# A change to a kernel

A Trainium2 kernel in raw Bass. Each change is traced through the code before it is run; then its result is given, and at the end why.

## The inputs

From the reference program:

~~~python
kernel_name = 'mk_sandwich_d4_jaxref_r4_51ba25'
~~~

The reference program's inputs, by name, type and shape:

~~~text
L0_attn_x: float32 [4, 1024, 256]
L0_attn_w_q: float32 [256, 256]
L0_attn_w_k: float32 [256, 256]
L0_attn_w_v: float32 [256, 256]
L0_attn_w_o: float32 [256, 256]
L0_ffn_W: float32 [256, 256]
L0_ffn_b: float32 [256]
L0_ffn_lora_down: float32 [4, 100]
L0_ffn_lora_up: float32 [50, 4]
L0_ffn_down_aux: float32 [100, 256]
L0_ffn_up_aux: float32 [256, 50]
L1_attn_Wq: float32 [256, 256]
L1_attn_bq: float32 [256]
L1_attn_Wk: float32 [256, 32]
L1_attn_bk: float32 [32]
L1_attn_Wv: float32 [256, 32]
L1_attn_bv: float32 [32]
L1_attn_Wo: float32 [256, 256]
L1_attn_bo: float32 [256]
L1_ffn_gate_w: float32 [256, 16]
L1_ffn_gate_b: float32 [16]
L1_ffn_shared_wg: float32 [256, 128]
L1_ffn_shared_wu: float32 [256, 128]
L1_ffn_shared_wd: float32 [128, 256]
L1_ffn_experts_wg: float32 [16, 256, 128]
L1_ffn_experts_wu: float32 [16, 256, 128]
L1_ffn_experts_wd: float32 [16, 128, 256]
L2_attn_in_proj_w: float32 [1024, 256]
L2_attn_conv_w: float32 [512, 1, 4]
L2_attn_conv_b: float32 [512]
L2_attn_x_proj_w: float32 [96, 512]
L2_attn_dt_proj_w: float32 [512, 64]
L2_attn_dt_proj_b: float32 [512]
L2_attn_A_log: float32 [512, 16]
L2_attn_D: float32 [512]
L2_attn_out_proj_w: float32 [256, 512]
L2_ffn_w1_w: float32 [1024, 256]
L2_ffn_w1_s: float32 [1024]
L2_ffn_w2_w: float32 [1024, 256]
L2_ffn_w2_s: float32 [1024]
L2_ffn_h1_w: float32 [1024, 1024]
L2_ffn_h1_s: float32 [1024]
L2_ffn_h2_w: float32 [1024, 1024]
L2_ffn_h2_s: float32 [1024]
L2_ffn_w3_w: float32 [256, 1024]
L2_ffn_w3_s: float32 [256]
L3_attn_Wq: float32 [256, 256]
L3_attn_Wk: float32 [256, 256]
L3_attn_Wv: float32 [256, 256]
L3_attn_Wo: float32 [256, 256]
L3_attn_rel_emb: float32 [32, 16]
L3_ffn_W1: float32 [1024, 256]
L3_ffn_b1: float32 [1024]
L3_ffn_W2: float32 [256, 1024]
L3_ffn_b2: float32 [256]
~~~

## The kernel

This version passes the check below. Parts that the changes do not touch are left out, as marked.

~~~python
from contextlib import ExitStack
import numpy as np
import concourse.bass as bass
from concourse import mybir
F32 = mybir.dt.float32
BF16 = mybir.dt.bfloat16
I32 = mybir.dt.int32
U32 = mybir.dt.uint32
ALU = mybir.AluOpType
ACT = mybir.ActivationFunctionType
AX = mybir.AxisListType.X
P = 128
# ... lines 13 to 17 left out
TB = BT * P
NB = TILES // BT
# ... lines 20 to 26 left out
def wait(eng, sem, value):
    if not isinstance(value, int) or value > 0:
        eng.wait_ge(sem, value)
# ... lines 30 to 37 left out
class Chip:
    def __init__(self, nc, ctx):
# ... lines 40 to 49 left out
        self.psum = ctx.enter_context(nc.psum_tensor("banks", [P, 8, 512], F32))
# ... lines 51 to 56 left out
    def sem(self, name):
        self.sems.append(self.nc.alloc_semaphore(f"{self.name}_{name}"))
        return self.sems[-1]
# ... lines 60 to 62 left out
        for sem in self.sems:
# ... lines 64 to 106 left out
class PreNorm:
# ... lines 108 to 150 left out
    def scalar(self, act, n, parity, used, count):
        wait(act, self.turned, n + 1)
        wait(act, used, count)
        self.nc.scalar.copy(self.xt[:, parity], self.chip.psum[:, 0:KC, :]).then_inc(self.xt_ready, 1)
class PostNorm:
    def __init__(self, chip, s, bank, source=None, banks=()):
# ... lines 157 to 160 left out
        self.outs = [chip.psum[:, i:i + 2, :].rearrange("p b (k d) -> p (b k) d", d=D) for i in banks] \
# ... lines 162 to 208 left out
def projection(chip, name, weight, bias=None, source=None, lora=None, turned=False, ahead=None, head=None, following=None):
# ... lines 210 to 212 left out
    with ExitStack() as ctx:
# ... lines 214 to 232 left out
        if lora:
# ... lines 234 to 238 left out
            m1, m2 = s.sb("m1", [rank, D]), s.sb("m2", [ud, D])
# ... lines 240 to 259 left out
        def _(pe):
            def turn(n):
                if not own_norm:
                    rows = source[:, n * BT:(n + 1) * BT, :]
                elif n == 0:
# ... lines 265 to 278 left out
            if lora:
# ... lines 280 to 285 left out
                for c in range(KC):
                    last = nc.tensor.matmul(chip.psum[:, 6 + c, 0:D], m2[:, c * P:(c + 1) * P], lx[:],
# ... lines 288 to 308 left out
        def _(v):
# ... lines 310 to 333 left out
            if lora:
                for i, (t, bank) in enumerate(((m1, 4), (m2, 5))):
# ... lines 336 to 386 left out
        def _(act):
            def copy(n):
                wait(act, turned_in, n + 1)
                wait(act, projected, n - 1)
                nc.scalar.copy(xt[:, n % 2], chip.psum[:, 0:KC, :]).then_inc(xt_ready, 1)
# ... lines 392 to 399 left out
            copy(0)
            if own_norm:
                pre_apply(1)
            for n in range(NB):
                if n + 1 < NB:
                    copy(n + 1)
# ... lines 406 to 447 left out
def attention_inputs(chip, name, wq, wk, wv, scratch, v_sb, stacks, rope=None, scale=1.0, key_rows=None,
                     x_in=None):
    nc = chip.nc
    with ExitStack() as ctx:
# ... lines 452 to 468 left out
        banks = [chip.psum[:, 2:4, :], chip.psum[:, 4:6, :]]
# ... lines 470 to 508 left out
        def _(pe):
            pre.tensor(pe, 0)
            pe.wait_ge(loaded, 16 * (5 if rope else 7))
            def step(n, parity):
                wait(pe, pre.xt_ready, n + 1)
                xt = pre.xt[:, parity]
                for j, done in ((0, q_done), (1, k_done)):
                    wait(pe, used[j] if rope else rested[j], n)
                    for m in range(KC):
                        for c in range(KC):
                            last = nc.tensor.matmul(banks[j][:, m, :], w[:, j, c, m * P:(m + 1) * P],
# ... lines 520 to 531 left out
        def _(act):
            def high(n, j):
                wait(act, stored[j], n * stores)
                if rope:
                    wait(act, rotated[j], n + 1)
                    last = nc.scalar.copy(parts[j][:, 0], flat(value[j][:]))
                else:
                    wait(act, (q_done, k_done)[j], n + 1)
                    last = nc.scalar.activation(parts[j][:, 0], flat(banks[j]), ACT.Copy, scale=scale if j == 0 else 1.0)
                last.then_inc(high_cut[j], 1)
            def middle(n, j):
                wait(act, rested[j], n + 1)
                nc.scalar.copy(parts[j][:, 1], rest[j][:]).then_inc(middle_cut[j], 1)
            pre.scalar(act, 0, 0, v_done, 0)
            def step(n, parity):
# ... lines 547 to 556 left out
                nc.scalar.copy(v_sb[:, bass.ds(n * BT, BT), :, 0:HD],
# ... lines 558 to 585 left out
        def _(v):
            def multiply(n, parity, j):
                wait(v, (q_done, k_done)[j], n + 1)
                cs, sn = (t[:, parity * TB:(parity + 1) * TB] for t in (cos, sin))
                re, im = banks[j][:, 0, :], banks[j][:, 1, :]
# ... lines 591 to 594 left out
            def keep_rest(n, j):
# ... lines 596 to 598 left out
                else:
                    last = nc.vector.scalar_tensor_tensor(out=rest[j][:], in0=flat(banks[j]),
# ... lines 601 to 631 left out
def attention_core(chip, name, stacks, v_sb, y, scale):
# ... lines 633 to 647 left out
    with ExitStack() as ctx:
# ... lines 649 to 671 left out
        S2_BANK = [slot % 3 for slot in range(15)] + [1]
# ... lines 673 to 709 left out
        def tile(it, m, slot, passes):
            if slot % 2 or ("b" if slot >= NEXT else "a") not in passes:
                return None
            ahead = 2 if slot >= NEXT else 1
            return it + ahead, (m + ahead) % PERIOD, (slot - NEXT) // 2 % QT
        @block.sync
        def _(sp):
# ... lines 717 to 720 left out
            def load_bias(head, parity):
# ... lines 722 to 726 left out
                elif head >= 2:
# ... lines 728 to 745 left out
        def _(pe):
# ... lines 747 to 760 left out
            def pass2(item, b, t, half):
                slot = 2 * t + half
                if slot == 0:
# ... lines 764 to 766 left out
                wait(pe, s2_used, item * 2 * QT + slot - S2_LAST[slot] + 1)
                scores = s2[S2_BANK[slot]]
# ... lines 769 to 790 left out
            def step(it, m, passes):
                late = None
                for slot in range(16):
                    if late:
                        pass1(*late)
                    if "2" in passes:
                        pass2(it, m, slot // 2, slot % 2)
                    job, late = tile(it, m, slot, passes), None
                    if slot in PV_SLOTS and "3" in passes:
                        for kt in range(2):
                            pass3(it - 1, (m - 1) % PERIOD, 2 * PV_SLOTS.index(slot) + kt)
                        late = job
                    elif job:
# ... lines 804 to 806 left out
        def _(v):
# ... lines 808 to 833 left out
            def step(it, m, passes):
                for slot in range(16):
                    if slot == 2 * NEXT and "a" in passes:
                        turn_maximum(it + 1, (m + 1) % PERIOD)
                    if slot == PV_SLOTS[-1] and "3" in passes:
                        turn(it - 1, (m - 1) % PERIOD)
                    job = tile(it, m, slot, passes)
# ... lines 841 to 886 left out
        def _(act):
            def exponential(item, b, t, half):
                slot = 2 * t + half
                scores = s2[S2_BANK[slot]]
                if slot == 0:
                    wait(act, pv_done, item - 1)
                wait(act, s2_ready, item * 2 * QT + slot + 1)
                nc.scalar.activation(columns(probs[b % 2][:, t, :], half * 512, (half + 1) * 512), scores, ACT.Exp,
                                     scale=scale).then_inc(s2_used, 1)
            def step(it, m, passes):
                for slot in range(16):
                    if "2" in passes:
                        exponential(it, m, slot // 2, slot % 2)
# ... lines 900 to 920 left out
def ternary_mlp(chip, name, weights, head, x_out):
# ... lines 922 to 928 left out
    with ExitStack() as ctx:
# ... lines 930 to 1102 left out
        def _(act):
            def x_first(n):
                wait(act, turned, n + 1)
                wait(act, hid_ready, (n - 1) * HT)
                nc.scalar.copy(x_part(n, 0), turn_banks).then_inc(x_high, 1)
            def x_second(n):
                wait(act, x_rested, n + 1)
                nc.scalar.copy(x_part(n, 1), x_rest[:]).then_inc(x_middle, 1)
# ... lines 1111 to 1116 left out
            def h_first(i):
                wait(act, hid_used, 2 * i + 2)
                wait(act, projected, i // HP - 1)
                nc.scalar.copy(h_part(i, 0), h_pair(i)).then_inc(h_high, 1)
            def h_second(i):
                wait(act, h_rested, i + 1)
                nc.scalar.copy(h_part(i, 1), h_rest[:, i % 2]).then_inc(h_middle, 1)
# ... lines 1124 to 1201 left out
def mixture(chip, name, gate_w, gate_b, w_up, wd, counts, ids, x_rows, y_rows, norms, following):
# ... lines 1203 to 1212 left out
    with ExitStack() as ctx:
# ... lines 1214 to 1229 left out
        both, run = s.sb("both", [P, experts, TILES]), s.sb("run", [P, experts, TILES])
# ... lines 1231 to 1396 left out
        def _(act):
            def copy_xt(n):
                act.wait_ge(turned, n + 1)
                nc.scalar.copy(xt[:, :, n * TB:(n + 1) * TB], PS[:, 2 * (n % 2):2 * (n % 2) + 2, :]).then_inc(xt_ready, 1)
# ... lines 1401 to 1424 left out
            def copy_block(b):
                act.wait_ge(b_turned, b + 1)
                wait(act, b_up, b - 1)
                nc.scalar.copy(cols[:, b % 2].rearrange("p c n -> p (c n)"), PS[:, 2 + b % 2, 0:D]).then_inc(b_cols, 1)
# ... lines 1429 to 1645 left out
class LocalStacks:
    CT = 2
# ... lines 1648 to 1691 left out
def windowed_inputs(chip, name, w_in, b_in, k_bias, v_bias, scratch, k_scratch, v_scratch, window, stacks, masks, head):
# ... lines 1693 to 1695 left out
    with ExitStack() as ctx:
# ... lines 1697 to 1799 left out
        def _(act):
            pre.scalar(act, 0, 0, kv_done, 0)
            act.wait_ge(loaded, 64)
            def step(n, parity):
# ... lines 1804 to 1812 left out
                nc.scalar.copy(q_parts[:, 0], q_flat).then_inc(q_high, 1)
# ... lines 1814 to 1819 left out
                nc.scalar.copy(v_f[:, parity], v_bank).then_inc(v_ready, 1)
                wait(act, q_rested, n + 1)
                nc.scalar.copy(q_parts[:, 1], q_rest[:]).then_inc(q_middle, 1)
                wait(act, k_used, n + 1)
                wait(act, k_stored, n * 48)
                nc.scalar.copy(k_parts[:, 0], k_f[:]).then_inc(k_high, 1)
                wait(act, k_rested, n + 1)
                nc.scalar.copy(k_parts[:, 1], k_rest[:]).then_inc(k_middle, 1)
# ... lines 1828 to 1850 left out
def windowed_core(chip, name, stacks, y, window):
# ... lines 1852 to 1858 left out
    CT = stacks.CT
# ... lines 1860 to 1865 left out
    with ExitStack() as ctx:
# ... lines 1867 to 1901 left out
        def _(pe):
# ... lines 1903 to 1926 left out
            def pass2(chunk, u):
                item, g, b, t0 = place(chunk)
                unit = chunk * 4 + u
                if u == 0:
                    pe.wait_ge(row_ready[chunk % 2], 64 * (chunk // 2 + 1))
                wait(pe, s2_used, unit - 1)
                at = t0 * P + u * QB
                scores = s2[unit % 2].rearrange("p (h q) -> p h q", q=QB)
# ... lines 1935 to 2035 left out
        def _(act):
# ... lines 2037 to 2040 left out
            for unit in range(CHUNKS * 4):
                pair = unit // 2
                chunk = unit // 4 + SLOTS - 1
                if unit % 4 == 0 and LOADED < chunk < CHUNKS:
                    ask(chunk)
                if unit % 2 == 0:
                    wait(act, pv_done, pair - 1)
                act.wait_ge(s2_ready, unit + 1)
                nc.scalar.activation(probs[pair % 2][:, unit % 2].rearrange("p h q -> p (h q)"), s2[unit % 2], ACT.Exp)\
                    .then_inc(s2_used, 1)
FUSED = {
    "y": 7,
    "post": 8,
    "pre_l": 15,
# ... lines 2055 to 2061 left out
    "skip": [21, 26],
    "xt": 27,
    "x": [30, 33, 37, 39],
    "xs": [35, 38, 40, 46],
    "gelu": [32, 35, 38, 42, 44, 47, 49, 50, 58, 59, 61, 62, 63, 5, 11, 11],
    "xp": 49,
    "gated": [46, 63],
    "post_stats": 5,
    "pre_l_stats": 9,
    "pre_stats": 12,
    "remainder": [56, 12],
    "step_size": [60, 20],
    "scale_out": [14, 14],
    "post_l_stats": 16,
    "up": [17, 17, 18, 19, 20, 21, 21, 23],
    "conv": [30, 32, 37, 42],
    "post_pow": 4,
    "residual": 4,
    "pre_l_pow": 6,
    "pre_pow": 7,
    "post_l_pow": 10,
    "residual_l": 11,
    "stream": [0, 6, 15, 15, 21, 21, 22, 22, 24, 27, 32, 33, 37, 46, 48, 50, 53, 56, 58, 58, 59, 62],
    "bc_store": 46,
    "bc_wait": 53,
    "turn": 0,
    "in": [1, 2, 3, 4],
    "bias_load": 8,
    "bias_tables": 30,
    "bias_store": 50,
    "bias_pe": [2, 5],
    "xp_pe": 7,
    "dt_pe": 8,
}
def scan_and_mlp(chip, name, a, m, pre, bias):
    nc = chip.nc
    inner, states = a["log"].shape[1] * P, a["log"].shape[2]
    CT = inner // P
    rank = a["w_dt"].shape[0]
    TAPS = a["taps"].shape[2]
    HT = m["scales"].shape[2]
    UNITS = states * CT
    HALF = UNITS // 2
    PAIRS = UNITS // 2
    ADDS = PAIRS - CT // 2 - 1
    LAG = 3
    MAIN = 2 * HT - LAG
    AT = FUSED
    LOADS = UNITS // 2
    WR, BR, DR, CR, LB = 4, 4, 4, 4, 4
    DA, H = 4, 6
    with ExitStack() as ctx:
        s = Scope(nc, ctx, name)
        w_in, w_x = s.sb("w_in", [P, KC, 2 * inner]), s.sb("w_x", [P, CT, rank + 2 * states])
        w_dt, w_out = s.sb("w_dt", [rank, inner]), s.sb("w_out", [P, CT, D])
        taps, conv_b, dt_b, skip = (s.sb(n, [P, CT] + x) for n, x in
                                    (("taps", [TAPS]), ("conv_b", []), ("dt_b", []), ("skip", [])))
        decay = s.sb("decay", [P, CT, states])
        xc = s.sb("xc", [P, CT, TAPS - 1 + TB])
        zs = s.sb("zs", [P, CT, TB])
        xs = [s.sb(f"xs{i}", [P, CT, TB]) for i in range(2)]
        dt, u = s.sb("dt", [P, CT, TB]), s.sb("u", [P, CT, TB])
        x_dbl = s.sb("x_dbl", [rank + 2 * states, TB])
        bc = s.sb("bc", [P, BR, 2, TB])
        dbx, hc, ys = s.sb("dbx", [P, DR, TB]), s.sb("hc", [P, CR, TB]), s.sb("ys", [P, CT, TB])
        carry = s.sb("carry", [P, states, CT])
        rows, xt, xtl = s.sb("rows", [P, BT, D]), s.sb("xt", [P, KC, TB]), s.sb("xtl", [P, KC, TB])
        ha, hb = s.sb("ha", [P, HT, TB]), s.sb("hb", [P, HT, TB])
        ring = s.sb("ring", [P, WR, HT * P])
        sc, so = s.sb("sc", [P, 4, HT]), s.sb("so", [P, D])
        ea, eb = ys, s.sb("eb", [P, 2, TB])
        scaled = hb[:, 0:2, :].rearrange("p b (k d) -> p (b k) d", d=D)
        gate = hb[:, 4:6, :]
        post = ScaledNorm(chip, s, "post")
        pre_l, post_l = ScaledNorm(chip, s, "pre_l"), ScaledNorm(chip, s, "post_l")
        first_loaded, xc_cleared = s.sem("first_loaded"), s.sem("xc_cleared")
        loaded, decay_ready, decay_exp = s.sem("loaded"), s.sem("decay_ready"), s.sem("decay_exp")
        filled = [s.sem(f"filled{i}") for i in range(LB)]
        taken = [s.sem(f"taken{i}") for i in range(LB)]
        weight_loaded = [s.sem(f"weight_loaded{i}") for i in range(WR)]
        bc_loaded = [s.sem(f"bc_loaded{i}") for i in range(BR)]
        bc_stored = s.sem("bc_stored")
        rows_ready, rows_l_ready = s.sem("rows_ready"), s.sem("rows_l_ready")
        post_ready, post_l_ready = s.sem("post_ready"), s.sem("post_l_ready")
        added, added_l = s.sem("added"), s.sem("added_l")
        tap_done, conv_ready, xc_kept = s.sem("tap_done"), s.sem("conv_ready"), s.sem("xc_kept")
        skip_done = s.sem("skip_done")
        abs_done = s.sem("abs_done")
        exp_ready, one_ready, ln_ready = s.sem("exp_ready"), s.sem("one_ready"), s.sem("ln_ready")
        dt_ready, u_ready = s.sem("dt_ready"), s.sem("u_ready")
        softened = s.sem("softened")
        da_ready, dbx_ready, h_ready, hc_ready = (s.sem(n) for n in ("da_ready", "dbx_ready", "h_ready", "hc_ready"))
        add_done, y_ready = s.sem("add_done"), s.sem("y_ready")
        bc_rows = nc.dram_tensor(f"{name}_bc_rows", (NB, 2, states, TB), F32).ap()
        banks = chip.psum
        groups = [f"turn0.{c}" for c in range(KC)] + [f"in0.{i}" for i in range(CT)] + ["xp0", "dt0.0", "dt0.1"]
        for n in range(NB + 2):
            b, b2, more = n - 1, n - 2, n + 1 < NB
            groups += [f"hid{b2}.{MAIN}"] if b2 >= 0 else []
            groups += [f"y{b}.{i}" for i in range(2) if 0 <= b < NB]
            groups += [f"hid{b2}.{q}" for q in range(MAIN + 1, 2 * HT) if b2 >= 0]
            groups += [f"z{n}.{i}" for i in range(CT) if n < NB]
            groups += [f"dt{n}.{i}" for i in (2, 3) if n < NB]
            groups += [f"out{b2}.{i}" for i in range(2) if b2 >= 0]
            groups += [f"turn_l{b}.{c}" for c in range(KC) if 0 <= b < NB]
            groups += [f"{k}{b}.{j}" for j in range(HT) for k in ("gate", "up") if 0 <= b < NB]
            for q in range(MAIN):
                groups += [f"turn{n + 1}.{c}" for c in range(KC) if q == AT["turn"] and more]
                groups += [f"in{n + 1}.{AT['in'].index(q)}"] if q in AT["in"] and more else []
                groups += [f"xp{n + 1}"] if q == AT["xp_pe"] and more else []
                groups += [f"dt{n + 1}.{i}" for i in (0, 1) if q == AT["dt_pe"] and more]
                groups += [f"hid{b}.{q}"] if 0 <= b < NB else []
        place = {g: (i % LB, i // LB + 1) for i, g in enumerate(groups)}
        weights, last_user = [], []
        for n in range(1, NB + 2):
            b, b2 = n - 1, n - 2
            if b2 >= 0:
                for q in range(MAIN, 2 * HT):
                    weights.append((b2, HT // 2 + q))
                    last_user.append(f"hid{b2}.{q}")
                for i in range(2):
                    weights.append((b2, HT // 2 + 2 * HT + i))
                    last_user.append(f"out{b2}.1")
            if b < NB:
                for i in range(HT // 2):
                    weights.append((b, i))
                    last_user.append(f"up{b}.{2 * i + 1}")
                for q in range(MAIN):
                    weights.append((b, HT // 2 + q))
                    last_user.append(f"hid{b}.{q}")
        weight_at = {w: i for i, w in enumerate(weights)}
        def bank_for(pe, group):
            bank, use = place[group]
            wait(pe, taken[bank], use - 1)
            return bank
        def full(eng, group):
            bank, use = place[group]
            eng.wait_ge(filled[bank], use)
            return bank
        def moved(eng, group):
            bank, use = place[group]
            eng.wait_ge(taken[bank], use)
        def weight_for(pe, b, i):
            w = weight_at[b, i]
            pe.wait_ge(weight_loaded[w % WR], 16 * (w // WR + 1))
            return ring[:, w % WR, :]
        def unit(k):
            mh, r = divmod(k, HALF)
            st, m2 = divmod(r, 2)
            return st, 2 * mh + m2, m2
        def sums_to(n, k):
            if k < 0:
                return sums_to(n - 1, k + UNITS) if n else 0
            mh, r = divmod(k, HALF)
            return n * ADDS + min(mh * (HALF // 2 - 1) + r // 2, ADDS)
        def tokens(n):
            return chip.x[:, n * BT:(n + 1) * BT, :]
        rel_emb, onehot, sides_in, table, bands, far = bias
        buckets = rel_emb.shape[0]
        emb, emb_rows = zs[0:buckets, 0, 0:32], zs[0:buckets, 1, 0:P]
        hot = bc[0:buckets].rearrange("p a b t -> p (a b t)")
        vals, near_rest, far_rest, far_parts = hc[:, 0:2], hc[:, 2], hc[:, 3, 0:2], hc[:, 3, 8:14]
        near, far_cut = dbx[:].bitcast(BF16)[:, 0:3, 0:TB], dbx[:].bitcast(BF16)[:, 3, 0:6]
        sides, side, far_rows = (t[:].bitcast(BF16) for t in (ys, dt, u))
        lo, hi = SEQ - P - REACH, SEQ + P + REACH
        bias_loaded, spread = s.sem("bias_loaded"), s.sem("spread")
        made, far_made = s.sem("made"), s.sem("far_made")
        vals_ready, near_ready, far_ready = s.sem("vals_ready"), s.sem("near_ready"), s.sem("far_ready")
        block = ctx.enter_context(nc.Block())
        @block.sync
        def _(sp):
            for t, src in ((w_in, a["w_in"].rearrange("(c p) n -> p c n", p=P)), (taps, a["taps"]),
                           (conv_b, a["conv_b"])):
                sp.dma_start(t[:], src).then_inc(first_loaded, 16)
            for t, src in ((w_x, a["w_x"].rearrange("(c p) n -> p c n", p=P)), (w_dt, a["w_dt"]),
                           (dt_b, a["dt_b"]), (decay, a["log"]),
                           (w_out, a["w_out"].rearrange("(c p) n -> p c n", p=P)), (skip, a["skip"]),
                           (sc, m["scales"]),
                           (so, bass.AP(tensor=m["s3"].tensor, offset=0, ap=[[0, P], [1, D]]))):
                sp.dma_start(t[:], src).then_inc(loaded, 16)
            issued = 0
            def weights_to(end):
                nonlocal issued
                while issued < min(end, len(weights)):
                    if issued >= WR:
                        full(sp, last_user[issued - WR])
                    sp.dma_start(ring[:, issued % WR, :], m["stream"][weights[issued][1]])\
                        .then_inc(weight_loaded[issued % WR], 16)
                    issued += 1
            def bc_load(n, i):
# ... lines 2252 to 2260 left out
            def load_bias():
                sp.wait_ge(y_ready, 2 * NB)
                sp.wait_ge(dbx_ready, NB * PAIRS)
                sp.wait_ge(da_ready, NB * UNITS)
# ... lines 2265 to 2284 left out
            for n in range(NB + 1):
# ... lines 2286 to 2288 left out
                for k in range(UNITS):
                    if k % 2 == 0 and n < NB:
# ... lines 2291 to 2293 left out
                        elif more:
# ... lines 2295 to 2309 left out
        def _(g):
            nc.gpsimd.memset(xc[:, :, 0:TAPS - 1], 0.0).then_inc(xc_cleared, 1)
            def pair_product(n, i):
# ... lines 2313 to 2316 left out
                wait(g, h_ready, n * UNITS + 2 * i - DR + 2)
# ... lines 2318 to 2321 left out
            def pair_sum(n, i):
                mh, st = divmod(i, HALF // 2)
                if st and i < PAIRS - 1:
                    wait(g, hc_ready, n * UNITS + 2 * i + 2)
                    wait(g, add_done, sums_to(n, 2 * i - 1))
                    at = 2 * i % CR
                    nc.gpsimd.tensor_tensor(ys[:, 2 * mh:2 * mh + 2], ys[:, 2 * mh:2 * mh + 2], hc[:, at:at + 2], ALU.add)\
                        .then_inc(add_done, 1)
            def residual(n):
                wait(g, post_ready, n + 1)
                nc.gpsimd.tensor_tensor(tokens(n), tokens(n), rows[:], ALU.add).then_inc(added, 1)
            def residual_l(n):
                wait(g, post_l_ready, n + 1)
                nc.gpsimd.tensor_tensor(tokens(n), tokens(n), scaled, ALU.add).then_inc(added_l, 1)
            for n in range(NB + 2):
                b, b2 = n - 1, n - 2
                for i in range(PAIRS):
                    if i == 1 and n < NB:
                        wait(g, y_ready, 2 * n)
                    if i == AT["remainder"][1] // 2 + 2 and n < NB:
                        g.wait_ge(softened, 2 * n + 2)
                    if i == AT["step_size"][1] // 2 + 2 and n < NB:
                        g.wait_ge(u_ready, 2 * n + 2)
                    if i == AT["gated"][0] // 2 + 2 and n < NB:
                        g.wait_ge(y_ready, 2 * n + 1)
                    if i == AT["remainder"][0] // 2 + 2 and n + 1 < NB:
                        g.wait_ge(softened, 2 * n + 3)
                    if n < NB:
                        pair_product(n, i)
                    if i < 2 and 0 <= b < NB:
                        pair_sum(b, PAIRS - 2 + i)
                    if i >= 2 and n < NB:
                        pair_sum(n, i - 2)
                    if i == AT["post_pow"] and 0 <= b < NB:
                        post.gpsimd(g, b)
                    if i == AT["residual"] and 0 <= b < NB:
                        residual(b)
                    if i == AT["pre_l_pow"] and 0 <= b < NB:
                        pre_l.gpsimd(g, b)
                    if i == AT["pre_pow"] and n + 1 < NB:
                        pre.gpsimd(g, n + 1)
                    if i == AT["post_l_pow"] and b2 >= 0:
                        post_l.gpsimd(g, b2)
                    if i == AT["residual_l"] and b2 >= 0:
                        residual_l(b2)
        @block.tensor
        def _(pe):
            def turn(src, c, group):
                bank = bank_for(pe, group)
                for k in range(BT):
                    last = nc.tensor.transpose(banks[:, bank, k * P:(k + 1) * P],
                                               src[:, k, c * P:(c + 1) * P], chip.ident[:])
                last.then_inc(filled[bank], 1)
            def turn_rows(n, c):
                pe.wait_ge(rows_ready, n + 1)
                turn(rows, c, f"turn{n}.{c}")
            def project_x(n, i):
                bank = bank_for(pe, f"in{n}.{i}")
                for c in range(KC):
                    moved(pe, f"turn{n}.{c}")
                    last = nc.tensor.matmul(banks[:, bank, :], w_in[:, c, i * P:(i + 1) * P], xt[:, c, :],
                                            start=(c == 0), stop=(c == KC - 1))
                last.then_inc(filled[bank], 1)
            def project_z(n, i):
                bank = bank_for(pe, f"z{n}.{i}")
                for c in range(KC):
                    last = nc.tensor.matmul(banks[:, bank, :], w_in[:, c, inner + i * P:inner + (i + 1) * P],
                                            xt[:, c, :], start=(c == 0), stop=(c == KC - 1))
                last.then_inc(filled[bank], 1)
            def project_dbl(n):
                bank = bank_for(pe, f"xp{n}")
                for i in range(CT):
                    moved(pe, f"in{n}.{i}")
                    last = nc.tensor.matmul(banks[0:rank + 2 * states, bank, :], w_x[:, i, :], xs[n % 2][:, i, :],
                                            start=(i == 0), stop=(i == CT - 1))
                last.then_inc(filled[bank], 1)
            def project_dt(n, i):
                moved(pe, f"xp{n}")
                bank = bank_for(pe, f"dt{n}.{i}")
                nc.tensor.matmul(banks[:, bank, :], w_dt[:, i * P:(i + 1) * P], x_dbl[0:rank, :],
                                 start=True, stop=True).then_inc(filled[bank], 1)
            def outputs(n, i):
                pe.wait_ge(y_ready, 2 * (n + 1))
                bank = bank_for(pe, f"y{n}.{i}")
                for k in range(2):
                    t = 2 * i + k
                    for c in range(CT):
                        last = nc.tensor.matmul(banks[:, bank, k * D:(k + 1) * D], xs[n % 2][:, c, t * P:(t + 1) * P],
                                                w_out[:, c, :], start=(c == 0), stop=(c == CT - 1))
                last.then_inc(filled[bank], 1)
            def mlp_out(b, i):
                bank = bank_for(pe, f"out{b}.{i}")
                wo = [weight_for(pe, b, HT // 2 + 2 * HT + j) for j in range(2)]
                for k in range(2):
                    t = 2 * i + k
                    for j in range(HT):
                        moved(pe, f"hid{b}.{HT + j}")
                        at = (j % 4) * D
                        last = nc.tensor.matmul(banks[:, bank, k * D:(k + 1) * D], ha[:, j, t * P:(t + 1) * P],
                                                wo[j // 4][:, at:at + D], start=(j == 0), stop=(j == HT - 1))
                last.then_inc(filled[bank], 1)
            def pair(b, j):
                w = weight_for(pe, b, j // 2)
                for i, kind in enumerate(("gate", "up")):
                    bank = bank_for(pe, f"{kind}{b}.{j}")
                    for c in range(KC):
                        moved(pe, f"turn_l{b}.{c}")
                        at = ((j % 2 * 2 + i) * KC + c) * P
                        last = nc.tensor.matmul(banks[:, bank, :], w[:, at:at + P], xtl[:, c, :],
                                                start=(c == 0), stop=(c == KC - 1))
                    last.then_inc(filled[bank], 1)
            def hidden(b, q):
# ... lines 2434 to 2436 left out
                for c in range(HT):
# ... lines 2438 to 2441 left out
                    last = nc.tensor.matmul(banks[:, bank, :], w[:, c * P:(c + 1) * P], src[:, c, :],
                                            start=(c == 0), stop=(c == HT - 1))
                last.then_inc(filled[bank], 1)
            def bias_values():
                pe.wait_ge(bias_loaded, 48)
                for j in range(2):
                    for i in range(4):
                        at = (4 * j + i) * TB
                        last = nc.tensor.matmul(banks[i * 32:(i + 1) * 32, DA + j, :], emb, hot[:, at:at + TB],
                                                start=True, stop=True)
                    last.then_inc(made, 1)
            def far_values():
                pe.wait_ge(spread, 1)
                for i, at in enumerate((0, 2 * SEQ - 2)):
                    last = nc.tensor.matmul(banks[:, H, i:i + 1], emb_rows, hot[:, at:at + 1], start=True, stop=True)
# ... lines 2457 to 2503 left out
                    if n == NB and q == AT["bias_pe"][1]:
                        far_values()
                    if 0 <= b < NB:
                        hidden(b, q)
        @block.scalar
        def _(act):
            def take(group, out, kind=ACT.Copy, **scale):
                bank = full(act, group)
                nc.scalar.activation(out, banks[0:out.shape[0], bank, :], kind, **scale).then_inc(taken[bank], 1)
            def take_turned(n, c):
                if n:
                    full(act, f"z{n - 1}.{CT - 1}")
                take(f"turn{n}.{c}", xt[:, c, :])
            def take_x(n, i):
                wait(act, xc_kept, n)
                bank = full(act, f"in{n}.{i}")
                nc.scalar.activation(xc[:, i, TAPS - 1:], banks[:, bank, :], ACT.Copy)
                nc.scalar.activation(banks[:, bank, :], banks[:, bank, :], ACT.Identity, scale=taps[:, i, TAPS - 1:TAPS],
                                     bias=conv_b[:, i:i + 1]).then_inc(tap_done, 1)
            def silu_x(n, i):
                act.wait_ge(conv_ready, n * CT + i + 1)
                bank = place[f"in{n}.{i}"][0]
                nc.scalar.activation(xs[n % 2][:, i, :], banks[:, bank, :], ACT.Silu).then_inc(taken[bank], 1)
            def scale_skip(n, half):
                act.wait_ge(u_ready, 2 * n + half + 1)
                for i in (2 * half, 2 * half + 1):
                    nc.scalar.activation(xs[n % 2][:, i, :], xs[n % 2][:, i, :], ACT.Copy, scale=skip[:, i:i + 1])\
                        .then_inc(skip_done, 1)
            def exponential(n, k):
                st, mt, m2 = unit(k)
                act.wait_ge(dt_ready, 2 * n + 1 + k // HALF)
                wait(act, h_ready, n * UNITS + k - 1)
                nc.scalar.activation(banks[:, DA + m2, :], dt[:, mt], ACT.Exp, scale=decay[:, mt, st:st + 1])\
                    .then_inc(da_ready, 1)
            def gelu(b, q):
                if q == 0:
                    wait(act, added_l, b)
                i, j = divmod(q, HT)
                take(f"hid{b}.{q}", (hb, ha)[i][:, j, :], ACT.Gelu, scale=sc[:, 2 + i, j:j + 1])
            def silu_gate(b, j):
                if j >= 2:
                    moved(act, f"up{b}.{j - 2}")
                take(f"gate{b}.{j}", gate[:, j % 2, :], ACT.Silu, scale=sc[:, 0, j:j + 1])
            def soften(n, half):
                at = slice(2 * half, 2 * half + 2)
                wait(act, y_ready, 2 * n - 1 + half)
                for i in (2 * half, 2 * half + 1):
                    bank = full(act, f"dt{n}.{i}")
                    nc.scalar.activation(ea[:, i, :], banks[:, bank, :], ACT.Abs, bias=dt_b[:, i:i + 1])\
                        .then_inc(abs_done, 1)
                    nc.scalar.activation(u[:, i, :], banks[:, bank, :], ACT.Relu, bias=dt_b[:, i:i + 1])\
                        .then_inc(taken[bank], 1)
                act.wait_ge(abs_done, n * CT + 2 * half + 2)
                nc.scalar.activation(ea[:, at], ea[:, at], ACT.Exp, scale=-1.0).then_inc(exp_ready, 1)
                act.wait_ge(exp_ready, 2 * n + half + 1)
                nc.scalar.activation(eb[:], ea[:, at], ACT.Identity, bias=1.0).then_inc(one_ready, 1)
            def logarithm(n, half):
                act.wait_ge(one_ready, 2 * n + half + 1)
                nc.scalar.activation(dt[:, 2 * half:2 * half + 2], eb[:], ACT.Ln).then_inc(ln_ready, 1)
            pre.scalar(act, 0, lambda k: tokens(0)[:, k, :], lambda k: rows[:, k, :]).then_inc(rows_ready, 1)
            for c in range(KC):
                take_turned(0, c)
            act.wait_ge(first_loaded, 16 * 3)
            for i in range(CT):
                take_x(0, i)
            for i in range(CT):
                silu_x(0, i)
            take("xp0", x_dbl[:])
            act.wait_ge(decay_ready, 1)
            nc.scalar.activation(decay[:], decay[:], ACT.Exp).then_inc(decay_exp, 1)
            act.wait_ge(loaded, 16 * 8)
            soften(0, 0)
            logarithm(0, 0)
            for n in range(NB + 2):
                b, b2, more = n - 1, n - 2, n + 1 < NB
                have = 0 <= b < NB
                for k in range(UNITS):
                    if n < NB:
                        exponential(n, k)
                    for q in range(MAIN, 2 * HT):
                        if k == AT["gelu"][q] and b2 >= 0:
                            gelu(b2, q)
                    if k == AT["y"] and have:
                        for i in range(2):
                            take(f"y{b}.{i}", rows[:, 2 * i:2 * i + 2, :].rearrange("p k d -> p (k d)"))
                    if k == AT["post"] and have:
                        post.scalar(act, b, lambda t: rows[:, t, :], lambda t: rows[:, t, :]).then_inc(post_ready, 1)
                    if k == AT["pre_l"] and have:
                        wait(act, added, n)
                        pre_l.scalar(act, b, lambda t: tokens(b)[:, t, :], lambda t: rows[:, t, :])\
                            .then_inc(rows_l_ready, 1)
                    if k == AT["z"] and n < NB:
                        wait(act, y_ready, 2 * n)
                        for i in range(CT):
                            take(f"z{n}.{i}", zs[:, i, :], ACT.Silu)
                    if k == AT["soften"][1] and n < NB:
                        soften(n, 1)
                    if k == AT["log"][1] and n < NB:
                        logarithm(n, 1)
                    if k == AT["turn_l"] and have:
                        for c in range(KC):
                            take(f"turn_l{b}.{c}", xtl[:, c, :])
                    if k == AT["post_l"] and b2 >= 0:
                        post_l.scalar(act, b2, lambda t: scaled[:, t, :], lambda t: scaled[:, t, :])\
                            .then_inc(post_l_ready, 1)
                    for j in range(HT):
                        if k == AT["gate"][j] and have:
                            silu_gate(b, j)
                    if k == AT["pre"] and more:
                        if have:
                            full(act, f"turn_l{b}.{KC - 1}")
                        pre.scalar(act, n + 1, lambda t: tokens(n + 1)[:, t, :], lambda t: rows[:, t, :])\
                            .then_inc(rows_ready, 1)
                    for half in range(2):
                        if k == AT["skip"][half] and n < NB:
                            scale_skip(n, half)
                    if k == AT["xt"] and more:
                        for c in range(KC):
                            take_turned(n + 1, c)
                    for i in range(CT):
                        if k == AT["x"][i] and more:
                            take_x(n + 1, i)
# ... lines 2626 to 2628 left out
                    for q in range(MAIN):
                        if k == AT["gelu"][q] and have:
# ... lines 2631 to 2638 left out
        def _(v):
            def gated(n, half):
# ... lines 2641 to 2643 left out
                if half:
                    v.wait_ge(hc_ready, (n + 1) * UNITS)
                    last = (UNITS - 2) % CR
                    nc.vector.tensor_tensor(mine[:, at], mine[:, at], hc[:, last:last + 2], ALU.add)
                    v.drain()
                v.wait_ge(add_done, sums_to(n, (half + 1) * HALF) if not half else (n + 1) * ADDS)
# ... lines 2650 to 2652 left out
                nc.vector.tensor_tensor(mine[:, at], mine[:, at], zs[:, at], ALU.mult).then_inc(y_ready, 1)
            def convolve(n, c):
                bank = place[f"in{n}.{c}"][0]
                v.wait_ge(tap_done, n * CT + c + 1)
                for j in range(TAPS - 1):
                    if j:
                        v.drain()
                    last = nc.vector.scalar_tensor_tensor(out=banks[:, bank, :], in0=xc[:, c, j:j + TB],
                                                          scalar=taps[:, c, j:j + 1], in1=banks[:, bank, :],
                                                          op0=ALU.mult, op1=ALU.add)
                last.then_inc(conv_ready, 1)
                if c == CT - 1:
                    v.drain()
                    if n % 2 == 0:
                        nc.vector.tensor_copy(xc[:, :, 0:TAPS - 1], xc[:, :, TB:TB + TAPS - 1]).then_inc(xc_kept, 1)
                    else:
                        nc.vector.memset(xc[:, :, 0:TAPS - 1], 0.0).then_inc(xc_kept, 1)
            def scale_out(b, i):
                bank = full(v, f"out{b}.{i}")
                for k in range(2):
                    last = nc.vector.tensor_tensor(scaled[:, 2 * i + k, :], banks[:, bank, k * D:(k + 1) * D], so[:], ALU.mult)
                last.then_inc(taken[bank], 1)
            def remainder(n, half):
                at = slice(2 * half, 2 * half + 2)
                v.wait_ge(one_ready, 2 * n + half + 1)
                nc.vector.scalar_tensor_tensor(out=ea[:, at], in0=eb[:], scalar=-1.0, in1=ea[:, at],
                                               op0=ALU.add, op1=ALU.subtract)
                moved(v, f"dt{n}.{2 * half + 1}")
                v.drain()
                nc.vector.tensor_tensor(ea[:, at], u[:, at], ea[:, at], ALU.subtract).then_inc(softened, 1)
            def step_size(n, half):
                at = slice(2 * half, 2 * half + 2)
                v.drain()
                v.wait_ge(ln_ready, 2 * n + half + 1)
                nc.vector.tensor_tensor(dt[:, at], dt[:, at], ea[:, at], ALU.add).then_inc(dt_ready, 1)
                v.drain()
                nc.vector.tensor_tensor(u[:, at], dt[:, at], xs[n % 2][:, at], ALU.mult).then_inc(u_ready, 1)
            def scan(n, k):
                st, mt, m2 = unit(k)
                v.wait_ge(da_ready, n * UNITS + k + 1)
                if k % 2 == 0:
                    v.wait_ge(dbx_ready, n * PAIRS + k // 2 + 1)
                wait(v, hc_ready, n * UNITS + k - 1)
                start = carry[:, st, mt:mt + 1] if n % 2 else 0.0
                nc.vector.tensor_tensor_scan(out=banks[:, H + m2, :], data0=banks[:, DA + m2, :], data1=dbx[:, k % DR],
                                             initial=start, op0=ALU.mult, op1=ALU.add).then_inc(h_ready, 1)
            def times_c(n, k):
                st, mt, m2 = unit(k)
                load = n * LOADS + k // 2
                v.wait_ge(h_ready, n * UNITS + k + 1)
                if n % 2 == 0:
                    nc.vector.tensor_copy(carry[:, st, mt:mt + 1], banks[:, H + m2, TB - 1:TB])
                if st:
                    wait(v, add_done, sums_to(n, k - CR))
                nc.vector.tensor_tensor(hc[:, k % CR] if st else ys[:, mt], banks[:, H + m2, :], bc[:, load % BR, 1],
                                        ALU.mult).then_inc(hc_ready, 1)
            def up_times_gate(b, j):
                moved(v, f"gate{b}.{j}")
                bank = full(v, f"up{b}.{j}")
                nc.vector.scalar_tensor_tensor(out=ha[:, j, :], in0=banks[:, bank, :], scalar=sc[:, 1, j:j + 1],
                                               in1=gate[:, j % 2, :], op0=ALU.mult, op1=ALU.mult)\
                    .then_inc(taken[bank], 1)
            def bias_tables():
                v.wait_ge(bias_loaded, 48)
                nc.vector.tensor_copy(emb_rows.rearrange("b (h t) -> b h t", t=SEQ_TILES),
                                      emb[:, 0:HEADS].unsqueeze(2).to_broadcast([buckets, HEADS, SEQ_TILES]))\
                    .then_inc(spread, 1)
                for j in range(2):
                    v.wait_ge(made, j + 1)
                    last = nc.vector.tensor_copy(vals[:, j], banks[:, DA + j, :])
                last.then_inc(vals_ready, 1)
                v.drain()
                nc.vector.tensor_copy(near[:, 0], vals[:, 0])
                v.drain()
                nc.vector.tensor_tensor(near_rest, vals[:, 0], near[:, 0], ALU.subtract)
                v.drain()
                nc.vector.tensor_copy(near[:, 1], near_rest)
                v.drain()
                nc.vector.tensor_tensor(near[:, 2], near_rest, near[:, 1], ALU.subtract).then_inc(near_ready, 1)
                parts, cut = (t.rearrange("p (a b) -> p a b", a=3) for t in (far_parts, far_cut))
                v.wait_ge(far_made, 1)
                nc.vector.tensor_copy(cut[:, 0], banks[:, H, 0:2])
                v.drain()
                nc.vector.tensor_tensor(far_rest, banks[:, H, 0:2], cut[:, 0], ALU.subtract)
                v.drain()
                nc.vector.tensor_copy(cut[:, 1], far_rest)
                v.drain()
# ... lines 2740 to 2742 left out
                v.drain()
                for i in range(3):
                    nc.vector.tensor_scalar(side[:, i], sides[:, 0], parts[:, i, 0:1], None, ALU.mult)
                v.drain()
                for i in range(3):
                    last = nc.vector.scalar_tensor_tensor(out=far_rows[:, i], in0=sides[:, 1], scalar=parts[:, i, 1:2],
                                                          in1=side[:, i], op0=ALU.mult, op1=ALU.add)
                last.then_inc(far_ready, 1)
            v.wait_ge(loaded, 16 * 8)
            nc.vector.tensor_scalar(decay[:], decay[:], 80.0, None, ALU.min).then_inc(decay_ready, 1)
            v.wait_ge(first_loaded, 16 * 3)
            v.wait_ge(xc_cleared, 1)
            for c in range(CT):
                convolve(0, c)
            v.wait_ge(decay_exp, 1)
            nc.vector.tensor_scalar(decay[:], decay[:], -1.0, None, ALU.mult)
            remainder(0, 0)
            step_size(0, 0)
            for n in range(NB + 2):
                b, b2, more = n - 1, n - 2, n + 1 < NB
                have = 0 <= b < NB
                if n < NB:
                    scan(n, 0)
                for k in range(UNITS):
                    if n < NB:
                        if k + 1 < UNITS:
                            scan(n, k + 1)
                        times_c(n, k)
                    if k == AT["gated"][1] and n < NB:
                        gated(n, 1)
                    if k == AT["post_stats"] and have:
                        for i in range(2):
                            moved(v, f"y{b}.{i}")
                        post.statistics(v, lambda t: rows[:, t, :])
                    if k == AT["pre_l_stats"] and have:
                        v.wait_ge(added, n)
                        pre_l.statistics(v, lambda t: tokens(b)[:, t, :])
                    if k == AT["pre_stats"] and more:
                        pre.statistics(v, lambda t: tokens(n + 1)[:, t, :])
                    if k == AT["remainder"][1] and n < NB:
                        remainder(n, 1)
                    if k == AT["step_size"][1] and n < NB:
                        step_size(n, 1)
                    for i in range(2):
                        if k == AT["scale_out"][i] and b2 >= 0:
                            scale_out(b2, i)
                    if k == AT["post_l_stats"] and b2 >= 0:
                        v.drain()
                        post_l.statistics(v, lambda t: scaled[:, t, :])
                    for j in range(HT):
                        if k == AT["up"][j] and have:
                            up_times_gate(b, j)
                    for i in range(CT):
                        if k == AT["conv"][i] and more:
                            convolve(n + 1, i)
                    if n == NB and k == AT["bias_tables"]:
                        bias_tables()
                    if k == AT["gated"][0] and n < NB:
                        gated(n, 0)
                    if k == AT["remainder"][0] and more:
                        remainder(n + 1, 0)
                    if k == AT["step_size"][0] and more:
                        step_size(n + 1, 0)
PHASES = ["L0_attn", "L0_ffn", "L1_attn", "L1_ffn", "L2_attn", "L2_ffn", "L3_attn", "L3_ffn"]
def build(nc, a, out):
    with ExitStack() as ctx:
        chip = Chip(nc, ctx)
        table = nc.dram_tensor("bias_table", (HEADS, 2 * SEQ), F32).ap()
        bands = nc.dram_tensor("band_tables", (3, HEADS, 2 * SEQ), BF16).ap()
# ... lines 2812 to 2874 left out
    a.update(l0f_w=t(i["L0_ffn_W"]), l0f_b=row(i["L0_ffn_b"]), l0f_down=t(i["L0_ffn_lora_down"]),
             l0f_down_aux=np.asarray(i["L0_ffn_down_aux"]), l0f_up=t(i["L0_ffn_lora_up"]),
             l0f_up_aux=t(i["L0_ffn_up_aux"]))
    halves = lambda m: np.ascontiguousarray(
        np.asarray(m).reshape(HEADS, HD // 2, 2, D).transpose(3, 2, 0, 1).reshape(D, D))
    a.update(l0_wq=halves(i["L0_attn_w_q"]), l0_wk=halves(i["L0_attn_w_k"]), l0_wv=t(i["L0_attn_w_v"]),
             l0_wo=t(i["L0_attn_w_o"]))
    angle = np.power(np.float32(10000.0), np.float32(2.0) * np.arange(HD // 2, dtype=np.float32) / np.float32(HD))
    theta = np.arange(SEQ, dtype=np.float32)[None, :] * np.tile(angle, HEADS)[:, None]
    a.update(rope_cos=np.cos(theta), rope_sin=np.sin(theta))
    a.update(l3_wq=t(i["L3_attn_Wq"]), l3_wk=t(i["L3_attn_Wk"]), l3_wv=t(i["L3_attn_Wv"]), l3_wo=t(i["L3_attn_Wo"]),
             l3_rel=np.asarray(i["L3_attn_rel_emb"]))
    a["l1_w"] = np.concatenate([np.asarray(i[f"L1_attn_W{n}"]) for n in "qkv"], axis=1)
    a.update(l1_bq=np.asarray(i["L1_attn_bq"]).reshape(-1, P).T, l1_bk=np.asarray(i["L1_attn_bk"]).reshape(-1, 1),
             l1_bv=row(i["L1_attn_bv"]), l1_wo=np.asarray(i["L1_attn_Wo"]), l1_bo=row(i["L1_attn_bo"]))
# ... lines 2890 to 2895 left out
    a.update(l2s_w_in=t(i["L2_attn_in_proj_w"]), l2s_w_x=t(i["L2_attn_x_proj_w"]), l2s_w_dt=t(i["L2_attn_dt_proj_w"]),
             l2s_w_out=t(i["L2_attn_out_proj_w"]), l2s_taps=by_channel(i["L2_attn_conv_w"]),
             l2s_conv_b=cols(i["L2_attn_conv_b"]), l2s_dt_b=cols(i["L2_attn_dt_proj_b"]),
             l2s_skip=cols(i["L2_attn_D"]), l2s_log=by_channel(i["L2_attn_A_log"]))
# ... lines 2900 to 2906 left out
    a.update(l3f_w1=t(i["L3_ffn_W1"]), l3f_b1=cols(i["L3_ffn_b1"]), l3f_w2=t(i["L3_ffn_W2"]),
             l3f_b2=row(i["L3_ffn_b2"]))
# ... lines 2909 to 2918 left out
    a.update(l1f_gate_w=np.asarray(i["L1_ffn_gate_w"]), l1f_gate_b=row(i["L1_ffn_gate_b"]),
             l1f_up=np.concatenate([shared(n).reshape(17, KC, P, P).transpose(2, 0, 1, 3) for n in ("wg", "wu")], axis=3),
             l1f_wd=shared("wd"),
             counts=np.arange(P, dtype=np.float32).reshape(1, -1),
             ids=(np.arange(2 * TILES, dtype=np.float32) * P + np.arange(1, P + 1, dtype=np.float32)[:, None]))
# ... lines 2924 to 2940 left out
~~~

## The check

Each version is built for the chip and then run in the instruction-level simulator with its race detector on. The run must end, and the outputs must be finite and agree with the reference within bounds. A version can fail by a data race, a semaphore race, a deadlock, NaN or inf, wrong values, a read of memory that it has not written, or a refusal by the build. The simulator fills memory that was never written with NaN and refuses most reads of bytes that still belong to an earlier tile.

## Change 1, to the kernel above

~~~diff
--- before.py
+++ after.py
@@ -2151,7 +2151,7 @@
         dt_ready, u_ready = s.sem("dt_ready"), s.sem("u_ready")
         softened = s.sem("softened")
         da_ready, dbx_ready, h_ready, hc_ready = (s.sem(n) for n in ("da_ready", "dbx_ready", "h_ready", "hc_ready"))
-        add_done, y_ready = s.sem("add_done"), s.sem("y_ready")
+        add_done, y_ready, carried = s.sem("add_done"), s.sem("y_ready"), s.sem("carried")
         bc_rows = nc.dram_tensor(f"{name}_bc_rows", (NB, 2, states, TB), F32).ap()
         banks = chip.psum
         groups = [f"turn0.{c}" for c in range(KC)] + [f"in0.{i}" for i in range(CT)] + ["xp0", "dt0.0", "dt0.1"]
@@ -2214,6 +2214,10 @@
                 return sums_to(n - 1, k + UNITS) if n else 0
             mh, r = divmod(k, HALF)
             return n * ADDS + min(mh * (HALF // 2 - 1) + r // 2, ADDS)
+        def copies_before(n, k):
+            if k < 2:
+                return copies_before(n - 1, k + UNITS) if n else 0
+            return n // 2 * UNITS + (k - 1 if n % 2 == 0 else UNITS)
         def tokens(n):
             return chip.x[:, n * BT:(n + 1) * BT, :]
         rel_emb, onehot, sides_in, table, bands, far = bias
@@ -2535,6 +2539,14 @@
                 wait(act, h_ready, n * UNITS + k - 1)
                 nc.scalar.activation(banks[:, DA + m2, :], dt[:, mt], ACT.Exp, scale=decay[:, mt, st:st + 1])\
                     .then_inc(da_ready, 1)
+                if k >= 2:
+                    keep_carry(n, k - 2)
+                elif n:
+                    keep_carry(n - 1, k - 2 + UNITS)
+            def keep_carry(n, k):
+                if n % 2 == 0:
+                    st, mt, m2 = unit(k)
+                    nc.scalar.copy(carry[:, st, mt:mt + 1], banks[:, H + m2, TB - 1:TB]).then_inc(carried, 1)
             def gelu(b, q):
                 if q == 0:
                     wait(act, added_l, b)
@@ -2693,6 +2705,7 @@
                 if k % 2 == 0:
                     v.wait_ge(dbx_ready, n * PAIRS + k // 2 + 1)
                 wait(v, hc_ready, n * UNITS + k - 1)
+                wait(v, carried, copies_before(n, k))
                 start = carry[:, st, mt:mt + 1] if n % 2 else 0.0
                 nc.vector.tensor_tensor_scan(out=banks[:, H + m2, :], data0=banks[:, DA + m2, :], data1=dbx[:, k % DR],
                                              initial=start, op0=ALU.mult, op1=ALU.add).then_inc(h_ready, 1)
@@ -2700,8 +2713,6 @@
                 st, mt, m2 = unit(k)
                 load = n * LOADS + k // 2
                 v.wait_ge(h_ready, n * UNITS + k + 1)
-                if n % 2 == 0:
-                    nc.vector.tensor_copy(carry[:, st, mt:mt + 1], banks[:, H + m2, TB - 1:TB])
                 if st:
                     wait(v, add_done, sums_to(n, k - CR))
                 nc.vector.tensor_tensor(hc[:, k % CR] if st else ys[:, mt], banks[:, H + m2, :], bc[:, load % BR, 1],
~~~

### Trace

1. The hunks, in order.
   - Hunk 1 adds the semaphore `carried`.
   - Hunk 2 adds the Python helper `copies_before(n, k)`, a target value for that semaphore.
   - Hunk 3 makes `exponential` call `keep_carry` for the unit two places back. `keep_carry` is a ScalarE copy from column `TB - 1` of PSUM bank `H + m2` (6 or 7) to one column of `carry`, and it increments `carried`.
   - Hunk 4 adds `wait(v, carried, copies_before(n, k))` before each scan.
   - Hunk 5 removes the VectorE copy of the same column from `times_c`.

2. Semaphore supply. About 45 names exist in the printed list before the seven bias ones, plus those of the norms. One more is small against 256 per core. The name is made through `s.sem`, as `add_done` is. How the scope clears semaphores is left out. `carried` has a single incrementing engine, ScalarE, in queue order, so no two different increments compete to meet a wait.

3. Does the copy see the finished scan? `exponential(n, k)` first runs `wait(act, h_ready, n * UNITS + k - 1)`. Scan (n, k-2) is increment number n·UNITS + k-1, so it has completed. At n=0, k=2 the value is 1, which is scan (0,0), and `keep_carry(0, 0)` reads bank 6. At n=0, k=3 the value is 2, which is scan (0,1), and bank 7 is read. At n=1, k=0 the value is UNITS-1, and `keep_carry(0, UNITS-2)` follows. Since HALF is even, k and k-2 share `m2`, so the bank is the right one. The written-before-read question closes at the `h_ready` wait.

4. Is the count right? For even n and k>=2, the copies (n,0) to (n,k-2) number k-1, added to n/2·UNITS from earlier even blocks.
   - `copies_before(0, 2)` is 1 and `copies_before(0, 3)` is 2.
   - `copies_before(1, 0)` calls (0, UNITS), giving UNITS-1. `copies_before(1, 1)` gives UNITS.
   - `copies_before(1, 2)` is 0·UNITS + UNITS.
   - `copies_before(2, 0)` calls (1, UNITS), giving UNITS, and `copies_before(2, 2)` gives UNITS+1.

   Every value matches the number of copies ScalarE has issued up to and including the call in the same-numbered `exponential`.

5. Can scan (n,k) overwrite bank `H + m2` under the copy of (n,k-2)? Its wait demands exactly that copy. For odd n, k=0, the bank was last read by copy (n-1, UNITS-2), which is number UNITS-1 of that block and is covered. For k=1 the last copy is covered. This write-after-read question closes at the new wait.

6. Is `carry` ready when an odd block reads it? Scan (1,0) needs copy (0,0), and the wait is for UNITS-1. Scan (1,UNITS-1) needs copy (0,UNITS-1), and the wait is for UNITS. In the other direction, copy (2,k) overwrites a column read by scan (1,k). The copy waits for `h_ready` of scan (2,k), and that increment number implies scan (1,k) is done. Both directions are ordered.

7. Is there a cycle? Scan (n,k) waits for a copy that directly follows `exponential(n, k)` on ScalarE. That exponential waits only for scan (n,k-2) and `dt_ready`. Scan (n,k) already waited for `da_ready` from the same exponential. The copy itself has no further wait. The last block is odd and makes no copies, so nothing waits for a copy that is never issued: the largest target is for scan (NB-1, UNITS-1). No deadlock appears.

8. Is the new operand legal? The copy is a ScalarE read of fp32 PSUM at a 4-byte start, written to fp32 SBUF `[P, 1]`. The closure `keep_carry` is defined before any call of `exponential`. This closes.

9. Who else touches banks 6 and 7 during the copy? Before the change, banks 6 and 7 of the scan were touched only by VectorE while it ran: `tensor_tensor_scan` writes them and `times_c` reads them. Now ScalarE is a second party. VectorE order is scan (k-2), times_c (k-3), scan (k-1), times_c (k-2), scan (k). Copy (k-2) starts after scan (k-2) and must end before scan (k). Inside that window lies times_c (k-2), which reads all of bank `H + m2`.

10. Is anything ordering copy (n,k-2) against times_c (n,k-2)? `times_c` waits for `h_ready` at n·UNITS+k-1, `add_done` when st is nonzero, and nothing on `carried` for this unit. The scan (k-1) just before it waits for `copies_before(n, k-1)`, which is k-2 for n=0 and so stops at copy (k-3). On the ScalarE side the preceding `exponential(n, k)` waits for `h_ready` only, not for `hc_ready` of unit k-2. Neither direction is ordered. With n=0, k=4: copy (0,2) reads bank 6 column `TB - 1`, and times_c (0,2) reads bank 6 columns 0 to `TB - 1`.

11. Does the pair matter, since both are reads? The bytes cannot be corrupted in the ordinary sense of a race. The Trainium skill's page on PSUM states that two engines on one bank and quadrant at the same time raise `PSUM_COLLISION`, ScalarE read with VectorE read included, and that colliding reads mostly return wrong data. All four quadrants are shared here.

12. Can they meet in time? If ScalarE is prompt, exponential (k) and the small copy take roughly the time VectorE spends on times_c (k-3) and scan (k-1). ScalarE also runs gelu, silu and norm work between exponentials, so its lag varies over the units of each block. A lag of a fraction of a microsecond puts the copy inside times_c (k-2). The chance repeats for every unit of each even block.

13. The rest of the passing structure. `silu_x` follows `conv_ready`, and `convolve` follows `tap_done`, so shared banks alternate by semaphore. In `soften`, both readers of a bank are on ScalarE. `far_values` writes bank 6 after `spread`, which VectorE raises long after the last copy. No further fault is found there.

14. Weighing. The byte-level ordering of `carry` and of the scan output is complete, the counts are exact, and no cycle exists. The one open item is the unordered ScalarE and VectorE read of bank 6 or 7, first possible at unit 0 of block 0 with times_c (0,0). Whether the detector counts two reads of one bank as a conflict is not shown, which leaves real room for a pass. By the chip's rule it is a bank conflict, so the forecast is a reported data race of that kind, with moderate confidence.

Verdict before the run: it fails with a data race (chance of passing: 42 in 100).

### Result

The version failed with a data race.

~~~text
PsumBankConflict: PSUM bank conflict (core 0): Activation READ(banks) and the earlier DVE READ(banks) both use PSUM bank 6, partitions 0-31, and nothing orders them: the earlier instruction is DVE instruction #2324 and engine Activation is only synchronized with DVE instructions through #2322.
Prior Instruction I-31577 : DVE TensorTensor wait:S[l2_h_ready]>=1 out=[dt.float32@l2_ys_set:[[2048, 128], [1, 512]]] in=[dt.float32@banks_set+3072:[[4096, 128], [1, 512]], dt.float32@l2_bc_set+512:[[4096, 128], [1, 512]]] op=AluOpType.mult  update:S[l2_hc_ready]++1
Current Instruction I-28535 : ACT TensorCopy out=[dt.float32@l2_carry_set:[[64, 128], [1, 1]]] in=[dt.float32@banks_set+3583:[[4096, 128], [1, 1]]]  update:S[l2_carried]++1
~~~

## Trying a fix

Step 10 found this. The earlier DVE READ, #2324, waiting for `l2_h_ready` at 1, is `times_c(0, 0)`; the Activation READ is copy (0,0) into `l2_carry`, synchronized only through #2322, on bank 6. The copy has to wait for the product's `hc_ready` count.

~~~diff
--- before.py
+++ after.py
@@ -2547,4 +2547,5 @@
                 if n % 2 == 0:
                     st, mt, m2 = unit(k)
+                    act.wait_ge(hc_ready, n * UNITS + k + 1)
                     nc.scalar.copy(carry[:, st, mt:mt + 1], banks[:, H + m2, TB - 1:TB]).then_inc(carried, 1)
             def gelu(b, q):
~~~

`times_c(n, k)` raises `hc_ready` to n·UNITS+k+1, so each copy follows that product, and `carried` still puts it before scan (n, k+2). That scan comes after the product on VectorE, so these waits form no direct cycle. The new risk is a deadlock through interleaved work: ScalarE stops slightly earlier than at the next `h_ready` wait, and some `FUSED` entries are left out. The printed positions leave room, which makes a pass likely. Chance of passing: 88 in 100.

The patched version passed the check.

The run confirms that `act.wait_ge(hc_ready, n * UNITS + k + 1)` orders each copy after the product of its unit, and that the left-out `FUSED` entries bring no deadlock in the simulator; the patched version was not run on a chip. It cures the fault and keeps the copy on ScalarE. It gives up the overlap of the copy with that product, and ScalarE's later work waits behind it.

## Why change 1 failed

The deciding rule is that two engines may not use one PSUM bank and quadrant unordered, reads included. It comes from the message and from the Trainium skill's page on PSUM. Before the change, `tensor_copy` and the multiply of `times_c` both sat on VectorE's queue, so a single engine made both reads. When the reads of two engines overlap on a chip, it raises an error and the values read can be wrong, as step 11 says.

The trace in hindsight. Steps 9 to 11 decided it, and step 14 named the exact pair, `times_c (0,0)` against the copy of unit 0.

One phrase in step 10 is false: "waits for `h_ready` only". `exponential` also waits for `dt_ready`, as step 7 says; that does not order the copy against `times_c` of the same unit, k-2.

Step 12's durations are a guess, and the finding does not need them. The recounts hold: 45 semaphores, copy targets 1, 2, UNITS - 1 and UNITS, and bank 6 for unit 2.

The first result settles step 14's doubt: the detector does count two reads of one bank by different engines. The patched version passed once `hc_ready` ordered them.

To carry over. When a PSUM access moves to another engine, order it against every access by a different engine to the same bank and quadrant, reads included, and not only against the write before and the overwrite after.
